# A change to a kernel

A Trainium2 kernel in raw Bass. Each change is traced through the code before it is run; then its result is given, and at the end why.

## The inputs

From the reference program:

~~~python
kernel_name = 'mk_hybrid_d1_jaxref_r8_3cb341'
~~~

The reference program's inputs, by name, type and shape:

~~~text
L0_attn_a_x: float32 [2, 1024, 128]
L0_attn_a_W_q: float32 [1024, 128]
L0_attn_a_W_k: float32 [1024, 128]
L0_attn_a_W_v: float32 [1024, 128]
L0_attn_a_W_o: float32 [128, 1024]
L0_attn_b_W_Iq: float32 [128, 128]
L0_attn_b_W_Ik: float32 [128, 128]
L0_attn_b_W_Iw: float32 [4, 128]
L0_attn_b_gate_bias: float32 [4]
L0_attn_b_head_importance_bias: float32 [16]
L0_attn_b_W_q: float32 [128, 128]
L0_attn_b_W_k: float32 [128, 128]
L0_attn_b_W_v: float32 [128, 128]
L0_attn_b_W_gv: float32 [128, 128]
L0_attn_b_W_go: float32 [128, 128]
L0_attn_b_W_o: float32 [128, 128]
L0_ffn_router_w: float32 [8, 128]
L0_ffn_W1: float32 [8, 128, 512]
L0_ffn_b1: float32 [8, 512]
L0_ffn_W2: float32 [8, 512, 128]
L0_ffn_b2: float32 [8, 128]
~~~

## The kernel

This version passes the check below. Parts that the changes do not touch are left out, as marked.

~~~python
from contextlib import ExitStack
import concourse.bass as bass
import numpy as np
from concourse import mybir
F32 = mybir.dt.float32
BF16 = mybir.dt.bfloat16
I32 = mybir.dt.int32
ALU = mybir.AluOpType
ACT = mybir.ActivationFunctionType
AX_X = mybir.AxisListType.X
P = 128
BATCH, SEQ, D = 2, 1024, 128
TOKENS = BATCH * SEQ
TILES = TOKENS // P
QT = SEQ // P
GROUPS = TILES // 4
# ... lines 17 to 19 left out
HEADS, HD = 16, 8
IDX_HEADS, D_IDX = 4, 32
HPI = HEADS // IDX_HEADS
# ... lines 23 to 25 left out
PAIRS = BATCH * IDX_HEADS
SPLITS = 6
Q_PART = [0, 1, 2, 0, 1, 0]
K_PART = [0, 0, 0, 1, 1, 2]
M_ROWS = 2
STACK = M_ROWS + SPLITS * HD
VW = HD + 1
MASKED = -1.0e30
TAKEN = -3.0e38
FUTURE = -2.0e38
FLOOR = -1.0e38
# ... lines 37 to 42 stand in the diff
EREST = CAP - EROWS
ORDER = [0, 2, 4, 6, 7, 5, 3, 1]
UNITS = [(hi, qt) for hi in range(IDX_HEADS) for qt in ORDER]
# ... lines 46 to 63 left out
EGROUPS = [(0, 512 * g, [P] * 4) for g in range(4)] + [
    (e, TOKENS + (e - 1) * CAP, [P, P, EREST]) for e in range(1, EXPERTS)]
EGROUPS = EGROUPS[4:] + EGROUPS[:4]
ETILE = []
_n = 0
for _g in EGROUPS:
# ... lines 70 to 75 stand in the diff
        self.index, self.engine, self.nth, self.count = {}, [], [], {"act": 0, "dve": 0}
    def add(self, key, engine):
        self.index[key] = len(self.engine)
        self.engine.append(engine)
        self.count[engine] += 1
        self.nth.append(self.count[engine])
    def fill(self, pe, key):
        n = self.index[key]
        if n >= 8:
            pe.wait_ge(self.freed[self.engine[n - 8]], self.nth[n - 8])
        return n % 8
    def read(self, engine, key):
        n = self.index[key]
        engine.wait_ge(self.ready, n + 1)
        return n % 8
def hybrid_block(nc, x, Wq_a, Wk_a, Wv_a, Wo_a, W_Iq, W_Ik, gate_bias, W_q, W_k, W_v, W_gv, W_go, W_o,
                 router_w, W1, b1, W2, b2, rope_cos, rope_sin, out):
    with ExitStack() as ctx:
        def sb(name, shape, dt=F32):
            return ctx.enter_context(nc.sbuf_tensor(name, shape, dt))
        def sem(name):
            return ctx.enter_context(nc.semaphore(name))
        def dram(name, shape, dt=F32):
            return nc.dram_tensor(name, shape, dt, kind="Internal").ap()
        PS = ctx.enter_context(nc.psum_tensor("PS", [P, 8, 512], F32))
        ident = sb("ident", [P, P])
# ... lines 102 to 108 stand in the diff
        X = sb("X", [P, TILES, D])
        XN = sb("XN", [P, TILES, D])
        XNT = sb("XNT", [P, TOKENS])
        stats = sb("stats", [P, TILES, 6])
        meanvar = sb("meanvar", [P, TILES, 2])
        std = sb("std", [P, TILES])
        rstd = sb("rstd", [P, TILES])
        eps = sb("eps", [P, 1])
        big = sb("big", [P, 3, 2048])
        wbT = sb("wbT", [P, 8, P])
        wswT = sb("wswT", [P, 2, P])
        rw = sb("rw", [EXPERTS, P])
        rwT = sb("rwT", [P, EXPERTS])
        b1r = sb("b1r", [EXPERTS * FC, P])
        b1T = sb("b1T", [P, EXPERTS * FC])
        b2r = sb("b2r", [1, EXPERTS * D])
        gbr = sb("gbr", [1, PAIRS])
        neg_gb = sb("neg_gb", [P, PAIRS])
# ... lines 127 to 130 left out
        arena = sb("arena", [P, 15360])
        wa = [arena[:, 1024 * i:1024 * (i + 1)].rearrange("p (c d) -> p c d", d=P) for i in range(4)]
        wb = arena[:, 4096:5120].rearrange("p (c d) -> p c d", d=P)
        wo_t = arena[:, 5120:6144].rearrange("p (c d) -> p c d", d=P)
        XG = arena[:, 0:GTILES * D].rearrange("p (j d) -> p j d", d=D)
# ... lines 136 to 142 stand in the diff
        BIAS = [arena[:, 7168 + 512 * i:7168 + 512 * (i + 1)].bitcast(BF16) for i in range(4)]
        KS = [arena[:, 9216 + 1024 * i:9216 + 1024 * (i + 1)].bitcast(BF16)
              .rearrange("p (a n) -> p a n", a=2) for i in range(2)]
        QSw = [arena[:, 11264 + 2048 * i:11264 + 2048 * (i + 1)] for i in range(2)]
        QS = [v.bitcast(BF16).rearrange("p (a b n) -> p a b n", a=2, b=2) for v in QSw]
# ... lines 148 to 152 left out
        VALL = sb("VALL", [P, PAIRS, QT, HPI, VW])
        OALL = XNT[:, :].rearrange("p (n t c) -> p n t c", n=PAIRS, t=QT)
        GO = big[:, 0, :].rearrange("p (t d) -> p t d", d=D)
# ... lines 156 to 164 stand in the diff
        mh = [sb(f"mh{i}", [P, 2, P], BF16) for i in range(2)]
        rden = sb("rden", [P, HPI])
        lg = sb("lg", [P, TILES, EXPERTS])
        r8a = sb("r8a", [P, TILES, EXPERTS])
        r8b = sb("r8b", [P, TILES, EXPERTS])
        ex = sb("ex", [P, TILES, EXPERTS])
# ... lines 171 to 177 stand in the diff
        pos = sb("pos", [P, TILES], I32)
        XS = dram("XS", [SLOTS, D])
# ... lines 180 to 183 left out
        wa_loaded = [sem(f"wa_loaded{i}") for i in range(4)]
        small_loaded = sem("small_loaded")
        experts_loaded = sem("experts_loaded")
        consts_set = sem("consts_set")
# ... lines 188 to 190 left out
        ps_ready = sem("ps_ready")
        act_freed, dve_freed = sem("act_freed"), sem("dve_freed")
        var_ready, std_ready, xn_ready, xnT_ready = sem("var_ready"), sem("std_ready"), sem("xn_ready"), sem("xnT_ready")
        dve_step = sem("dve_step")
        prepared = sem("prepared")
# ... lines 196 to 208 stand in the diff
        staged_qkv = [sem(f"staged_qkv{s}") for s in range(2)]
        ld_ready, expk_ready, nexp_ready, key_ready, top_step, bias_ready = (
            sem("ld_ready"), sem("expk_ready"), sem("nexp_ready"), sem("key_ready"), sem("top_step"), sem("bias_ready"))
        mx_ready, mx_read, mh_ready, mt_ready, mrow_ready = (
            sem("mx_ready"), sem("mx_read"), sem("mh_ready"), sem("mt_ready"), sem("mrow_ready"))
        key_step, bias_step, mx_step = sem("key_step"), sem("bias_step"), sem("mx_step")
        st_ready, prob_ready, pv_step, ot_ready, ft_ready, fin_step, o_ready = (
            sem("st_ready"), sem("prob_ready"), sem("pv_step"), sem("ot_ready"), sem("ft_ready"), sem("fin_step"), sem("o_ready"))
        o_stored = sem("o_stored")
        LOOP_SEMS = [ld_ready, expk_ready, nexp_ready, key_ready, top_step, bias_ready, mx_ready, mx_read, mh_ready,
                     mt_ready, mrow_ready, key_step, bias_step, mx_step, st_ready, prob_ready, pv_step, ot_ready, ft_ready,
                     fin_step, o_ready, o_stored]
# ... lines 221 to 227 stand in the diff
            for g in range(GROUPS):
                bk.add(("xT", k, g), "act")
# ... lines 230 to 232 left out
        def plan_ffn(f):
            bk.add(("logits", f), "dve")
# ... lines 235 to 240 stand in the diff
                for c in range(FC):
                    bk.add(("h", f, g, c), "act" if c % 2 else "dve")
# ... lines 243 to 246 left out
        for b in range(BATCH):
            bk.add(("G", b), "act")
            for i in range(4):
# ... lines 250 to 267 stand in the diff
        plan_residual(1)
        plan_xt(4)
        plan_ffn(1)
# ... lines 271 to 311 stand in the diff
            sp.dma_start(b1r[:, :], b1.rearrange("e (c p) -> (e c) p", p=P)).then_inc(small_loaded, 16)
            sp.dma_start(b2r[:, :], b2.rearrange("(a e) d -> a (e d)", a=1)).then_inc(small_loaded, 16)
# ... lines 314 to 322 stand in the diff
            whole = SLOTS // P
            sp.dma_start(XS[0:whole * P, :].rearrange("(p j) d -> p (j d)", p=P),
                         arena[:, 8192:8192 + whole * D]).then_inc(slots_zeroed, 16)
            sp.dma_start(XS[whole * P:SLOTS, :], arena[0:SLOTS - whole * P, 8192:8192 + D]).then_inc(slots_zeroed, 16)
# ... lines 327 to 345 left out
            sp.dma_start(rcos, rope_cos).then_inc(rope_loaded, 16)
            sp.dma_start(rsin, rope_sin).then_inc(rope_loaded, 16)
            for o in range(2):
                sp.wait_ge(idx_ready, GROUPS * (o + 1))
# ... lines 350 to 378 stand in the diff
                                 ).then_inc(o_stored, 16)
                sp.wait_ge(o_stored, 16 * IDX_HEADS)
                sp.wait_ge(iter_done, 4 * it + 4)
                sp.sem_inc(iter_seen, 1)
# ... lines 383 to 395 left out
        def _(pool):
            steps = [0]
            def step(ins):
                steps[0] += 1
                ins.then_inc(pool_step, 1)
# ... lines 401 to 406 stand in the diff
                           allow_small_or_imprecise_dtypes=True))
            for e in range(EXPERTS):
                step(pool.memset(pow16[:, e:e + 1], float(16 ** e)))
                step(pool.memset(slot_base[:, e:e + 1], float(TOKENS + (e - 1) * CAP if e else 0)))
# ... lines 411 to 418 stand in the diff
                step(pool.tensor_copy(ident4_b[:, h, :], ident[:, :]))
            settle()
            pool.sem_inc(consts_set, 1)
            pool.memset(arena[:, 8192:8192 + SLOTS // P * D], 0.0).then_inc(arena_zeroed, 1)
# ... lines 423 to 426 left out
            pool.sem_inc(consts_set, 1)
# ... lines 428 to 435 stand in the diff
                pool.wait_ge(scattered, 16 * TILES * (f + 1))
# ... lines 437 to 445 left out
            for s in range(2):
                step(pool.memset(KS[s][0:M_ROWS, :, :], 1.0))
# ... lines 448 to 453 stand in the diff
                    w = P * (qt + 1)
# ... lines 455 to 461 left out
                    pool.affine_select(out=kv[:, w - P:w], in_=kv[:, w - P:w], pattern=[[-1, P]], compare_op=ALU.is_ge,
                                       fill=FUTURE, base=0, channel_multiplier=1).then_inc(key_step, 1)
# ... lines 464 to 487 left out
                pool.sem_inc(iter_done, 1)
                pool.wait_ge(iter_go, it + 1)
                pool.sem_inc(iter_seen, 1)
# ... lines 491 to 518 stand in the diff
            for j, name in enumerate(("AT", "C")):
# ... lines 520 to 537 stand in the diff
                for i in range(4):
                    k = bk.read(act, ("U", b, i))
                    if b == 1 and i == 0:
                        act.wait_ge(ps_ready, bk.index[("M", 0)] + 1)
# ... lines 542 to 547 stand in the diff
                if f == 0:
# ... lines 549 to 552 left out
                for g, (e, s0, rows) in enumerate(EGROUPS):
                    n = sum(rows)
                    for c in range(1, FC, 2):
# ... lines 556 to 558 left out
                        act.activation(H[g % 2][:, c, 0:n], PS[:, k, 0:n], ACT.Relu,
                                       bias=b1T[:, FC * e + c:FC * e + c + 1]).then_inc(act_freed, 1)
# ... lines 561 to 565 left out
                    if rows[-1] < P:
                        act.copy(XG[0:rows[-1], j + full, :], y[0:rows[-1], full, :]).then_inc(h_ready, 1)
                    h_count[0] += 1 + (rows[-1] < P)
                    act.wait_ge(h_ready, h_count[0])
# ... lines 570 to 575 stand in the diff
            for o in range(2):
                for c in range(GROUPS):
                    k = bk.read(act, ("idx", o, c))
# ... lines 579 to 591 stand in the diff
                    hi, qt = UNITS[j]
# ... lines 593 to 639 left out
                act.wait_ge(ft_ready, NU)
# ... lines 641 to 647 stand in the diff
        def _(pe):
# ... lines 649 to 664 stand in the diff
                for a in range(4):
                    ins = pe.transpose(PS[:, k, P * a:P * a + P], wa[3][:, 4 * i + a, :], ident[:, :])
                ins.then_inc(ps_ready, 1)
# ... lines 668 to 715 left out
            def ffn(f, k_ln):
# ... lines 717 to 725 left out
                for g in range(GROUPS):
                    k = bk.fill(pe, ("keyrow", f, g))
                    for a in range(4):
# ... lines 729 to 734 stand in the diff
                    e, s0, rows = EGROUPS[g]
# ... lines 736 to 741 left out
                for g, (e, s0, rows) in enumerate(EGROUPS):
# ... lines 743 to 752 left out
                    for a, r in enumerate(rows):
                        y = PS[0:r, k, D * a:D * a + D]
                        mm(y, ones[0:1, 0:r], b2r[:, D * e:D * e + D], True, False)
# ... lines 756 to 761 stand in the diff
            for o in range(2):
                for c in range(GROUPS):
# ... lines 764 to 777 stand in the diff
            mm(PS[:, 6, 0:P], mh[0][:, 0, :], mh[0][:, 1, :])
            with pe.Fori(0, BATCH) as it:
                def loads(hi):
                    return 2 * it + (hi // 2 + 1)
                def indexer(j):
                    hi, qt = UNITS[j]
# ... lines 784 to 884 left out
        def _(dve):
            steps = [0]
            def step(ins):
                steps[0] += 1
                ins.then_inc(dve_step, 1)
            def settle():
                dve.wait_ge(dve_step, steps[0])
            def do(ins):
                step(ins)
                settle()
# ... lines 895 to 915 left out
            def over_tiles(v):
                return v.unsqueeze(1).to_broadcast([P, TILES, EXPERTS])
            def over_experts(v):
                return v.unsqueeze(2).to_broadcast([P, TILES, EXPERTS])
            def pick(dst, table):
                do(dve.tensor_tensor(r8b[:, :, :], og[:, 0, :, :], table, ALU.mult))
                do(dve.tensor_reduce(dst, r8b[:, :, :], AX_X, ALU.add))
            def ffn(f):
# ... lines 924 to 938 left out
                dve.sem_inc(onehot_ready, 1)
                pick(pw, over_tiles(pow16[:, :]))
                do(dve.tensor_tensor(skey[:, :], prob, pw, ALU.mult))
                dve.sem_inc(skey_ready, 1)
# ... lines 943 to 967 stand in the diff
                for e in range(2, EXPERTS):
# ... lines 969 to 979 stand in the diff
                        n = sum(rows)
# ... lines 981 to 991 left out
                for g in range(GROUPS):
                    xs = X[:, 4 * g:4 * g + 4, :]
                    ins = dve.tensor_tensor(xs, xs, XN[:, 4 * g:4 * g + 4, :], ALU.add)
# ... lines 995 to 1003 left out
            dve.wait_ge(prepared, 9)
# ... lines 1005 to 1039 stand in the diff
                    kv = KEY[j % 3][:, 0:P * (qt + 1)]
                    if r == 0:
# ... lines 1042 to 1057 left out
                def max_parts(j, part):
                    hl = mh[j % 2][:, :, :].rearrange("p a (b c) -> p a b c", b=2)
                    nm = negm[:, :].rearrange("p (a b) -> p a b", a=2)
                    if part == 0:
                        dve.wait_ge(mx_read, MX_BASE[j + 1])
                        if P * (UNITS[j][1] + 1) > 512:
                            ins = dve.tensor_tensor(negm[:, :], mx[:, 0, :], mx[:, 1, :], ALU.min)
# ... lines 1065 to 1144 left out
~~~

## The check

Each version is built for the chip and then run in the instruction-level simulator with its race detector on. The run must end, and the outputs must be finite and agree with the reference within bounds. A version can fail by a data race, a semaphore race, a deadlock, NaN or inf, wrong values, a read of memory that it has not written, or a refusal by the build. The simulator fills memory that was never written with NaN and refuses most reads of bytes that still belong to an earlier tile.

## Change 1, to the kernel above

~~~diff
--- before.py
+++ after.py
@@ -37,6 +37,7 @@
 SINK_KEY = 3.0e38
 EXPERTS, FF = 8, 512
 FC = FF // P
+HALF = TILES // 2
 CAP = 320
 SLOTS = TOKENS + (EXPERTS - 1) * CAP
 EROWS = 2 * P
@@ -70,6 +71,7 @@
     ETILE.append(_n)
     _n += len(_g[2])
 GTILES = _n
+ROPES = [(o, c) for b in range(BATCH) for o in range(2) for c in (2 * b, 2 * b + 1)]
 class Banks:
     def __init__(self, ready, freed):
         self.ready, self.freed = ready, freed
@@ -102,7 +104,8 @@
         ident_b = sb("ident_b", [P, P], BF16)
         ident4_b = sb("ident4_b", [P, HPI, P], BF16)
         ones = sb("ones", [P, P])
-        earlier = sb("earlier", [P, P])
+        later = sb("later", [P, P])
+        ones_b = sb("ones_b", [P, 1], BF16)
         expert_m8 = sb("expert_m8", [P, EXPERTS])
         pow16 = sb("pow16", [P, EXPERTS])
         slot_base = sb("slot_base", [P, EXPERTS])
@@ -136,7 +139,8 @@
         XGT = [arena[:, 4736 + 512 * i:4736 + 512 * (i + 1)] for i in range(2)]
         H = [arena[:, 5760 + 2048 * i:5760 + 2048 * (i + 1)].rearrange("p (f n) -> p f n", f=FC) for i in range(2)]
         KR = arena[:, 9856:9856 + 2048]
-        junk = arena[:, 11904:11904 + 2048]
+        ABOVE = [arena[:, 11904 + 512 * i:11904 + 512 * (i + 1)].bitcast(BF16) for i in range(3)]
+        TIED = [arena[:, 13440 + 64 * i:13440 + 64 * (i + 1)].bitcast(BF16) for i in range(2)]
         EXPK = [arena[:, 1024 * i:1024 * (i + 1)] for i in range(2)]
         KEY = [arena[:, 2048 + 1024 * i:2048 + 1024 * (i + 1)] for i in range(3)]
         PROB = [arena[:, 5120 + 512 * i:5120 + 512 * (i + 1)] for i in range(4)]
@@ -156,9 +160,10 @@
         SG = [sb(f"SG{i}", [P, D]) for i in range(2)]
         rcos = arena[:, 0:1024]
         rsin = arena[:, 1024:2048]
-        rt = [arena[:, 2048 + 512 * i:2048 + 512 * (i + 1)] for i in range(4)]
+        rsum = [arena[:, 2048 + 512 * i:2048 + 512 * (i + 1)] for i in range(3)]
+        rtmp = arena[:, 3584:4096]
         parts = [arena[:, 4096 + 768 * i:4096 + 768 * (i + 1)].bitcast(BF16)
-                 .rearrange("p (a n) -> p a n", a=3) for i in range(2)]
+                 .rearrange("p (a n) -> p a n", a=3) for i in range(3)]
         top8 = sb("top8", [P, 8])
         mx = sb("mx", [P, 2, HPI])
         negm = sb("negm", [P, HPI])
@@ -171,7 +176,6 @@
         og = sb("og", [P, 2, TILES, EXPERTS])
         r1 = sb("r1", [P, 8, TILES])
         skey = sb("skey", [P, TILES])
-        acc = sb("acc", [P, TILES, 3])
         cs = sb("cs", [P, 2, EXPERTS])
         ovr = sb("ovr", [P, EXPERTS])
         ovp = sb("ovp", [P, EXPERTS])
@@ -196,13 +200,17 @@
         g_ready, u_ready, m_ready = sem("g_ready"), sem("u_ready"), sem("m_ready")
         logit_ready, exp_ready, onehot_ready, skey_ready, kr_ready, pos_ready = (
             sem("logit_ready"), sem("exp_ready"), sem("onehot_ready"), sem("skey_ready"), sem("kr_ready"), sem("pos_ready"))
+        above_ready, above_read = sem("above_ready"), sem("above_read")
+        tied_ready, tied_read = sem("tied_ready"), sem("tied_read")
         scattered = sem("scattered")
         group_loaded = [sem(f"group_loaded{g}") for g in range(len(EGROUPS))]
         xgT_ready, h_ready, y_ready, y_stored, gathered = (
             sem("xgT_ready"), sem("h_ready"), sem("y_ready"), sem("y_stored"), sem("gathered"))
         idx_ready, idx_stored = sem("idx_ready"), sem("idx_stored")
         rope_loaded, parts_ready = sem("rope_loaded"), sem("parts_ready")
-        parts_stored = [sem(f"parts_stored{i}") for i in range(2)]
+        parts_stored = [sem(f"parts_stored{i}") for i in range(len(ROPES))]
+        rsum_ready, part0_ready, rest_ready, part1_ready = (
+            sem("rsum_ready"), sem("part0_ready"), sem("rest_ready"), sem("part1_ready"))
         sg_ready, v_ready = sem("sg_ready"), sem("v_ready")
         zero_rows_set, stack_ready = sem("zero_rows_set"), sem("stack_ready")
         staged_idx = [sem(f"staged_idx{s}") for s in range(2)]
@@ -221,7 +229,7 @@
         iter_done, iter_seen, iter_go = sem("iter_done"), sem("iter_seen"), sem("iter_go")
         res_ready, out_stored = sem("res_ready"), sem("out_stored")
         bk = Banks(ps_ready, {"act": act_freed, "dve": dve_freed})
-        PREP = ["wbT0", "wbT1", "small", "woT0", "woT1"] + [f"AT{i}" for i in range(4)] + [f"C{i}" for i in range(4)]
+        PREP = ["woT0", "woT1"] + [f"AT{i}" for i in range(4)] + [f"C{i}" for i in range(4)]
         for k in PREP:
             bk.add(k, "act")
         def plan_xt(k):
@@ -235,6 +243,8 @@
             bk.add(("counts", f), "dve")
             for g in range(GROUPS):
                 bk.add(("keyrow", f, g), "act")
+            for half in range(2):
+                bk.add(("rank", f, half), "dve")
             n = len(EGROUPS)
             bk.add(("gx", f, 0), "dve")
             for g in range(n):
@@ -250,18 +260,20 @@
                 bk.add(("U", b, i), "act")
             bk.add(("M", b), "act")
         plan_residual(0)
+        for k in ("wbT0", "wbT1", "small"):
+            bk.add(k, "act")
         plan_xt(1)
         plan_ffn(0)
         plan_xt(2)
         for o in range(2):
             for c in range(GROUPS):
                 bk.add(("idx", o, c), "act")
-        for o in range(2):
-            for c in range(GROUPS):
-                bk.add(("rope", o, c), "dve")
-                bk.add(("ropesw", o, c), "dve")
-        for t in range(TILES):
-            bk.add(("vg", t), "dve")
+        for o, c in ROPES:
+            bk.add(("rope", o, c), "dve")
+            bk.add(("ropesw", o, c), "dve")
+            if (o, c) == ROPES[len(ROPES) // 2 - 1]:
+                for t in range(TILES):
+                    bk.add(("vg", t), "dve")
         LOOP_START = len(bk.engine)
         loop_free = {e: bk.count[e] for e in ("act", "dve")}
         plan_xt(3)
@@ -271,41 +283,33 @@
         Y_STORES = 16 * sum(1 + (rows[-1] < P) for _, _, rows in EGROUPS)
         LN_AT = {0: 0, 1: 1, 2: 2, 4: 3}
         block = ctx.enter_context(nc.Block())
-        def stage_pair(sp, s, n):
+        stacks = dram("stacks", [BATCH, 2, IDX_HEADS, 2, 2, HD, SPLITS, SEQ], BF16)
+        stacks_by_row = stacks.rearrange("b o n a c d s t -> b o (n a c d) s t")
+        stacks_by_head = stacks.rearrange("b o n a c d s t -> b o n c (d s) a t")
+        idx_by_pair = dram("idx_by_pair", [2, PAIRS, D_IDX, SEQ])
+        STACK_RUNS = [[(0, 3, 0), (3, 2, 0), (5, 1, 0)], [(0, 3, 0), (3, 2, 1), (5, 1, 2)]]
+        VALLf = VALL[:, :, :, :, :].rearrange("p n t h v -> p (n t h v)")
+        def stage_pair(sp, s, b, hi):
+            n = IDX_HEADS * b + hi
             for o, dst in ((0, IQ[s]), (1, IK[s])):
-                sp.dma_start(dst, idx_n[o, n]).then_inc(staged_idx[s], 16)
-            for i in range(SPLITS):
-                for par in range(2):
-                    r = 64 * par + M_ROWS + HD * i
-                    sp.dma_start(QS[s][r:r + HD, :, par, :], part_n[n, 0, Q_PART[i], par]).then_inc(staged_qkv[s], 16)
-                    sp.dma_start(KS[s][r:r + HD, :, :], part_n[n, 1, K_PART[i], par]).then_inc(staged_qkv[s], 16)
+                sp.dma_start(dst, idx_by_pair[o, bass.ds(n, 1)].rearrange("n d t -> (n d) t")).then_inc(staged_idx[s], 16)
             for par in range(2):
                 r = 64 * par
+                for o, dst in ((0, QS[s][:, :, par, :]), (1, KS[s])):
+                    src = stacks_by_head[bass.ds(b, 1), o, hi, par].rearrange("b r a t -> (b r) a t")
+                    sp.dma_start(dst[r + M_ROWS:r + STACK, :, :], src).then_inc(staged_qkv[s], 16)
                 sp.dma_start(QS[s][r:r + M_ROWS, :, par, :], QS[s][r:r + M_ROWS, :, 1 - par, :]).then_inc(staged_qkv[s], 16)
             nv = QT * HPI * VW
             sp.dma_start(VA[s][:, :], VALLf[:, bass.ds(nv * n, nv)]).then_inc(staged_qkv[s], 16)
-        IDX_DMAS, QKV_DMAS = 2, 4 * SPLITS + 2 + 1
-        VALLf = VALL[:, :, :, :, :].rearrange("p n t h v -> p (n t h v)")
-        class Parts:
-            def __getitem__(self, k):
-                n, o, part, par = k
-                if isinstance(n, int):
-                    return parts_by_pair[n, o, part, :, par].rearrange("a d t -> d a t")
-                return parts_by_pair[bass.ds(n, 1), o, part, :, par].rearrange("n a d t -> d (n a) t")
-        class Idx:
-            def __getitem__(self, k):
-                o, n = k
-                if isinstance(n, int):
-                    return idx_by_pair[o, n]
-                return idx_by_pair[o, bass.ds(n, 1)].rearrange("n d t -> (n d) t")
-        part_n, idx_n = Parts(), Idx()
-        parts_by_pair = dram("parts_by_pair", [PAIRS, 2, 3, 2, 2, HD, SEQ], BF16)
-        idx_by_pair = dram("idx_by_pair", [2, PAIRS, D_IDX, SEQ])
+        IDX_DMAS, QKV_DMAS = 2, 7
         @block.sync
         def _(sp):
             xt = x.rearrange("b (t p) d -> p (b t) d", p=P)
             sp.dma_start(X[:, 0:8, :], xt[:, 0:8, :]).then_inc(x_loaded, 16)
             sp.dma_start(X[:, 8:16, :], xt[:, 8:16, :]).then_inc(x_loaded, 16)
+            sp.dma_start(wa[3].rearrange("p c d -> p (c d)"), Wo_a).then_inc(wa_loaded[3], 16)
+            for i, w in enumerate((Wq_a, Wk_a, Wv_a)):
+                sp.dma_start(wa[i], w.rearrange("(c p) d -> p c d", p=P)).then_inc(wa_loaded[i], 16)
             for i, w in enumerate((W_Iq, W_Ik, W_q, W_k, W_v, W_gv, W_go, W_o)):
                 sp.dma_start(wb[:, i, :], w).then_inc(small_loaded, 16)
             sp.dma_start(rw[:, :], router_w).then_inc(small_loaded, 16)
@@ -314,9 +318,6 @@
             for b in range(BATCH):
                 sp.dma_start(gbr[:, b * IDX_HEADS:(b + 1) * IDX_HEADS],
                              gate_bias.rearrange("(a e) -> a e", a=1)).then_inc(small_loaded, 16)
-            sp.dma_start(wa[3].rearrange("p c d -> p (c d)"), Wo_a).then_inc(wa_loaded[3], 16)
-            for i, w in enumerate((Wq_a, Wk_a, Wv_a)):
-                sp.dma_start(wa[i], w.rearrange("(c p) d -> p c d", p=P)).then_inc(wa_loaded[i], 16)
             sp.dma_start(W1s[:, :, :], W1.rearrange("e p f -> p e f")).then_inc(experts_loaded, 16)
             sp.dma_start(W2s[:, :, :, :], W2.rearrange("e (c p) d -> p e c d", p=P)).then_inc(experts_loaded, 16)
             sp.wait_ge(arena_zeroed, 1)
@@ -350,29 +351,30 @@
                 for b in range(BATCH):
                     sp.dma_start(idx_by_pair[o, b * IDX_HEADS:(b + 1) * IDX_HEADS].rearrange("n d t -> (n d) t"),
                                  big[:, o, b * SEQ:(b + 1) * SEQ]).then_inc(idx_stored, 16)
-            for o in range(2):
-                for c in range(GROUPS):
-                    i = GROUPS * o + c
-                    b, t0 = c // 2, (c % 2) * 512
-                    sp.wait_ge(parts_ready, i + 1)
-                    for a in range(3):
-                        for hi in range(IDX_HEADS):
-                            sp.dma_start(parts_by_pair[b * IDX_HEADS + hi, o, a].rearrange("a b d t -> (a b d) t")
-                                         [:, t0:t0 + 512], parts[i % 2][32 * hi:32 * hi + 32, a, :]
-                                         ).then_inc(parts_stored[i % 2], 16)
-            for i in range(2):
-                sp.wait_ge(parts_stored[i], 16 * 12 * GROUPS)
-            sp.wait_ge(idx_stored, 16 * 4)
-            sp.wait_ge(v_ready, TILES)
-            sp.wait_ge(stack_ready, 1)
-            stage_pair(sp, 0, 0)
+            for i, (o, c) in enumerate(ROPES):
+                t0 = (c % 2) * 512
+                sp.wait_ge(parts_ready, i + 1)
+                for s0, n, part in STACK_RUNS[o]:
+                    src = parts[i % 3][:, part:part + n, :]
+                    if n > 1 and o == 1:
+                        src = parts[i % 3][:, part:part + 1, :].to_broadcast([P, n, 512])
+                    sp.dma_start(stacks_by_row[c // 2, o][:, s0:s0 + n, t0:t0 + 512], src).then_inc(parts_stored[i], 16)
+                if i == len(ROPES) // 2 - 1:
+                    sp.wait_ge(idx_stored, 16 * 4)
+                    sp.wait_ge(v_ready, TILES)
+                    sp.wait_ge(stack_ready, 1)
+                    for k in range(i + 1):
+                        sp.wait_ge(parts_stored[k], 16 * len(STACK_RUNS[0]))
+                    stage_pair(sp, 0, 0, 0)
+            for k in range(len(ROPES) // 2, len(ROPES)):
+                sp.wait_ge(parts_stored[k], 16 * len(STACK_RUNS[0]))
             def iteration(it, last):
                 n0 = IDX_HEADS * it
-                stage_pair(sp, 1, n0 + 1)
+                stage_pair(sp, 1, it, 1)
                 for hi in range(IDX_HEADS):
                     if hi < 2 or (hi == 2 and not last):
                         sp.wait_ge(pv_step, KB_BASE[QT * (hi + 1)] * HPI)
-                        stage_pair(sp, hi % 2, n0 + hi + 2)
+                        stage_pair(sp, hi % 2, it + (hi + 2) // IDX_HEADS, (hi + 2) % IDX_HEADS)
                 for hi in range(IDX_HEADS):
                     sp.wait_ge(o_ready, QT * (hi + 1))
                     sp.dma_start(XNT[:, bass.ds(256 * (n0 + hi), 256)], OST[hi][:, :, :].rearrange("p t c -> p (t c)")
@@ -401,6 +403,7 @@
             def settle():
                 pool.wait_ge(pool_step, steps[0])
             step(pool.memset(ones[:, :], 1.0))
+            step(pool.memset(ones_b[:, :], 1.0))
             step(pool.memset(ident[:, :], 0.0))
             step(pool.memset(eps[:, :], LN_EPS))
             step(pool.iota(expert_m8[:, :], [[1, EXPERTS]], base=-EXPERTS, channel_multiplier=0,
@@ -411,8 +414,8 @@
             settle()
             step(pool.affine_select(out=ident[:, :], in_=ident[:, :], pattern=[[-1, P]], compare_op=ALU.not_equal,
                                     fill=1.0, base=0, channel_multiplier=1))
-            step(pool.affine_select(out=earlier[:, :], in_=ones[:, :], pattern=[[-1, P]], compare_op=ALU.is_gt,
-                                    fill=0.0, base=0, channel_multiplier=1))
+            step(pool.affine_select(out=later[:, :], in_=ones[:, :], pattern=[[1, P]], compare_op=ALU.is_gt,
+                                    fill=0.0, base=0, channel_multiplier=-1))
             settle()
             step(pool.tensor_copy(ident_b[:, :], ident[:, :]))
             for h in range(HPI):
@@ -428,8 +431,9 @@
             def move_tokens(f):
                 if f == 0:
                     pool.wait_ge(slots_zeroed, 32)
-                pool.wait_ge(pos_ready, f + 1)
                 for t in range(TILES):
+                    if t % HALF == 0:
+                        pool.wait_ge(pos_ready, 2 * f + t // HALF + 1)
                     pool.indirect_dma_start(out=XS[:, :], out_offset=bass.IndirectOffsetOnAxis(ap=pos[:, t:t + 1], axis=0),
                                             in_=XN[:, t, :], in_offset=None).then_inc(scattered, 16)
                 pool.wait_ge(y_stored, Y_STORES * (f + 1))
@@ -448,6 +452,10 @@
                 step(pool.memset(KS[s][64:64 + M_ROWS, :, :], 1.0))
             settle()
             pool.sem_inc(stack_ready, 1)
+            for i in range(len(ROPES)):
+                pool.wait_ge(part1_ready, i + 1)
+                pool.tensor_tensor(parts[i % 3][:, 2, :], rsum[i % 3], parts[i % 3][:, 1, :], ALU.subtract
+                                   ).then_inc(parts_ready, 1)
             with pool.Fori(0, BATCH) as it:
                 def key(j):
                     hi, qt = UNITS[j]
@@ -491,28 +499,12 @@
             move_tokens(1)
         @block.scalar
         def _(act):
-            def copy_out(key, dst, src, done, func=ACT.Copy, **kw):
-                act.activation(dst, src, func, **kw).then_inc(done, 1)
-            for i in range(2):
-                k = bk.read(act, f"wbT{i}")
-                src = PS[:, k, :].rearrange("p (a d) -> p a d", d=P)
-                act.copy(wbT[:, 4 * i:4 * i + 4, :], src).then_inc(prepared, 1)
-                if i == 0:
-                    for o in range(2):
-                        pr = src[:, 2 + o, :].rearrange("p (c r) -> p c r", r=2)
-                        dw = wswT[:, o, :].rearrange("p (c r) -> p c r", r=2)
-                        act.copy(dw[:, :, 0], pr[:, :, 1]).then_inc(prepared, 1)
-                        act.copy(dw[:, :, 1], pr[:, :, 0]).then_inc(prepared, 1)
-                    act.wait_ge(prepared, 5)
-                else:
-                    act.wait_ge(prepared, 6)
-                act.sem_inc(act_freed, 1)
-            k = bk.read(act, "small")
-            act.copy(rwT[:, :], PS[:, k, 0:EXPERTS]).then_inc(prepared, 1)
-            act.copy(b1T[:, :], PS[:, k, 64:64 + EXPERTS * FC]).then_inc(prepared, 1)
-            act.mul(neg_gb[:, :], PS[:, k, 128:128 + PAIRS], -1.0).then_inc(prepared, 1)
-            act.wait_ge(prepared, 9)
-            act.sem_inc(act_freed, 1)
+            def deviations(k):
+                act.wait_ge(var_ready, k + 1)
+                if k == 0:
+                    act.wait_ge(consts_set, 1)
+                act.activation(std[:, :], meanvar[:, :, 1], ACT.Sqrt, bias=eps[:, 0:1]).then_inc(std_ready, 1)
+            deviations(0)
             for i in range(2):
                 k = bk.read(act, f"woT{i}")
                 act.copy(wo_t[:, 4 * i:4 * i + 4, :], PS[:, k, :].rearrange("p (a d) -> p a d", d=P)).then_inc(act_freed, 1)
@@ -520,18 +512,15 @@
                 for i in range(4):
                     k = bk.read(act, f"{name}{i}")
                     act.copy(big[:, j, 512 * i:512 * i + 512], PS[:, k, :]).then_inc(act_freed, 1)
-            def transposed(k):
-                if k in (0, 1, 2, 4):
-                    act.wait_ge(var_ready, LN_AT[k] + 1)
-                    if k == 0:
-                        act.wait_ge(consts_set, 1)
-                    act.activation(std[:, :], meanvar[:, :, 1], ACT.Sqrt, bias=eps[:, 0:1]).then_inc(std_ready, 1)
+            def transposed(k, norm=True):
+                if norm:
+                    deviations(LN_AT[k])
                 if k == 3:
                     act.wait_ge(xn_ready, TILES * (k + 1))
                 for g in range(GROUPS):
                     b = bk.read(act, ("xT", k, g))
                     act.copy(XNT[:, 512 * g:512 * g + 512], PS[:, b, :]).then_inc(act_freed, 1)
-            transposed(0)
+            transposed(0, False)
             for b in range(BATCH):
                 k = bk.read(act, ("G", b))
                 act.copy(G[:, b, :], PS[:, k, 0:P]).then_inc(act_freed, 1)
@@ -542,6 +531,14 @@
                     act.copy(big[:, 2, 512 * i:512 * i + 512], PS[:, k, :]).then_inc(act_freed, 1)
                 k = bk.read(act, ("M", b))
                 act.mul(M[:, b, :], PS[:, k, 0:P], DK_A ** -0.5).then_inc(act_freed, 1)
+            def values_and_gates():
+                act.wait_ge(idx_stored, 64)
+                for t in range(TILES):
+                    k = bk.read(act, ("vg", t))
+                    act.activation(GO[:, t, :], PS[:, k, 256:384], ACT.Sigmoid).then_inc(sg_ready, 1)
+                    if t >= 2:
+                        act.wait_ge(v_ready, t - 1)
+                    act.activation(SG[t % 2][:, :], PS[:, k, 128:256], ACT.Sigmoid).then_inc(sg_ready, 1)
             def ffn(f):
                 act.wait_ge(logit_ready, f + 1)
                 act.activation(ex[:, :, :], r8a[:, :, :], ACT.Exp).then_inc(exp_ready, 1)
@@ -570,6 +567,26 @@
                     act.sem_inc(act_freed, 1)
                     act.sem_inc(y_ready, 1)
             h_count = [0]
+            for i in range(2):
+                k = bk.read(act, f"wbT{i}")
+                src = PS[:, k, :].rearrange("p (a d) -> p a d", d=P)
+                act.copy(wbT[:, 4 * i:4 * i + 4, :], src).then_inc(prepared, 1)
+                if i == 0:
+                    for o in range(2):
+                        pr = src[:, 2 + o, :].rearrange("p (c r) -> p c r", r=2)
+                        dw = wswT[:, o, :].rearrange("p (c r) -> p c r", r=2)
+                        act.copy(dw[:, :, 0], pr[:, :, 1]).then_inc(prepared, 1)
+                        act.copy(dw[:, :, 1], pr[:, :, 0]).then_inc(prepared, 1)
+                    act.wait_ge(prepared, 5)
+                else:
+                    act.wait_ge(prepared, 6)
+                act.sem_inc(act_freed, 1)
+            k = bk.read(act, "small")
+            act.copy(rwT[:, :], PS[:, k, 0:EXPERTS]).then_inc(prepared, 1)
+            act.copy(b1T[:, :], PS[:, k, 64:64 + EXPERTS * FC]).then_inc(prepared, 1)
+            act.mul(neg_gb[:, :], PS[:, k, 128:128 + PAIRS], -1.0).then_inc(prepared, 1)
+            act.wait_ge(prepared, 9)
+            act.sem_inc(act_freed, 1)
             transposed(1)
             ffn(0)
             transposed(2)
@@ -579,13 +596,17 @@
                     act.copy(big[:, o, 512 * c:512 * c + 512], PS[:, k, :]).then_inc(idx_ready, 1)
                     act.wait_ge(idx_ready, GROUPS * o + c + 1)
                     act.sem_inc(act_freed, 1)
-            act.wait_ge(idx_stored, 64)
-            for t in range(TILES):
-                k = bk.read(act, ("vg", t))
-                act.activation(GO[:, t, :], PS[:, k, 256:384], ACT.Sigmoid).then_inc(sg_ready, 1)
-                if t >= 2:
-                    act.wait_ge(v_ready, t - 1)
-                act.activation(SG[t % 2][:, :], PS[:, k, 128:256], ACT.Sigmoid).then_inc(sg_ready, 1)
+            for i in range(len(ROPES) + 1):
+                if i < len(ROPES):
+                    act.wait_ge(rsum_ready, i + 1)
+                    if i >= 3:
+                        act.wait_ge(parts_stored[i - 3], 16 * len(STACK_RUNS[0]))
+                    act.copy(parts[i % 3][:, 0, :], rsum[i % 3]).then_inc(part0_ready, 1)
+                if i >= 1:
+                    act.wait_ge(rest_ready, i)
+                    act.copy(parts[(i - 1) % 3][:, 1, :], rsum[(i - 1) % 3]).then_inc(part1_ready, 1)
+                if i == len(ROPES) // 2 - 1:
+                    values_and_gates()
             act.wait_ge(dve_freed, loop_free["dve"])
             with act.Fori(0, BATCH) as it:
                 def expk(j):
@@ -641,7 +662,7 @@
                 act.sem_inc(iter_done, 1)
                 act.wait_ge(iter_go, it + 1)
                 act.sem_inc(iter_seen, 1)
-            transposed(3)
+            transposed(3, False)
             transposed(4)
             ffn(1)
         @block.tensor
@@ -649,16 +670,6 @@
             def mm(out_, lhsT, rhs, start=True, stop=True):
                 return pe.matmul(out_, lhsT, rhs, start=start, stop=stop, skip_group_check=True)
             pe.wait_ge(consts_set, 1)
-            pe.wait_ge(small_loaded, 16 * 13)
-            for i in range(2):
-                k = bk.fill(pe, f"wbT{i}")
-                for a in range(4):
-                    ins = pe.transpose(PS[:, k, P * a:P * a + P], wb[:, 4 * i + a, :], ident[:, :])
-                ins.then_inc(ps_ready, 1)
-            k = bk.fill(pe, "small")
-            pe.transpose(PS[:, k, 0:EXPERTS], rw[:, :], ident[0:EXPERTS, 0:EXPERTS])
-            pe.transpose(PS[:, k, 64:64 + EXPERTS * FC], b1r[:, :], ident[0:EXPERTS * FC, 0:EXPERTS * FC])
-            mm(PS[:, k, 128:128 + PAIRS], ones[0:1, :], gbr[:, :]).then_inc(ps_ready, 1)
             pe.wait_ge(wa_loaded[3], 16)
             for i in range(2):
                 k = bk.fill(pe, f"woT{i}")
@@ -729,6 +740,23 @@
                         t = 4 * g + a
                         ins = pe.transpose(PS[:, k, P * a:P * a + P], skey[:, t:t + 1].to_broadcast([P, P]), ident[:, :])
                     ins.then_inc(ps_ready, 1)
+                for half in range(2):
+                    k = bk.fill(pe, ("rank", f, half))
+                    for j in range(TILES):
+                        n = (2 * f + half) * TILES + j
+                        pe.wait_ge(above_ready, n + 1)
+                        for t in range(HALF):
+                            ins = mm(PS[:, k, t:t + 1], ABOVE[n % 3][:, P * t:P * t + P], ones_b[:, :],
+                                     j == 0 and t == 0, j == TILES - 1)
+                        ins.then_inc(above_read, 1)
+                        if j // HALF == half:
+                            m = (2 * f + half) * HALF + j % HALF
+                            pe.wait_ge(tied_ready, m + 1)
+                            t = j % HALF
+                            mm(PS[:, k, t:t + 1], TIED[m % 2], ones_b[:, :], False, False).then_inc(tied_read, 1)
+                    pe.wait_ge(above_read, (2 * f + half + 1) * TILES)
+                    pe.wait_ge(tied_read, (2 * f + half + 1) * HALF)
+                    pe.sem_inc(ps_ready, 1)
                 if f == 0:
                     pe.wait_ge(experts_loaded, 32)
                 def gx(g):
@@ -756,6 +784,16 @@
                         for c in range(FC):
                             ins = mm(y, H[g % 2][:, c, P * a:P * a + r], W2s[:, e, c, :], False, c == FC - 1)
                     ins.then_inc(ps_ready, 1)
+            pe.wait_ge(small_loaded, 16 * 13)
+            for i in range(2):
+                k = bk.fill(pe, f"wbT{i}")
+                for a in range(4):
+                    ins = pe.transpose(PS[:, k, P * a:P * a + P], wb[:, 4 * i + a, :], ident[:, :])
+                ins.then_inc(ps_ready, 1)
+            k = bk.fill(pe, "small")
+            pe.transpose(PS[:, k, 0:EXPERTS], rw[:, :], ident[0:EXPERTS, 0:EXPERTS])
+            pe.transpose(PS[:, k, 64:64 + EXPERTS * FC], b1r[:, :], ident[0:EXPERTS * FC, 0:EXPERTS * FC])
+            mm(PS[:, k, 128:128 + PAIRS], ones[0:1, :], gbr[:, :]).then_inc(ps_ready, 1)
             transposes(1)
             ffn(0, 1)
             transposes(2)
@@ -764,14 +802,14 @@
                     after_act(("xT", 2, c))
                     k = bk.fill(pe, ("idx", o, c))
                     mm(PS[:, k, :], wbT[:, o, :], XNT[:, 512 * c:512 * c + 512]).then_inc(ps_ready, 1)
-            for o in range(2):
-                for c in range(GROUPS):
-                    for name, w in (("rope", wbT[:, 2 + o, :]), ("ropesw", wswT[:, o, :])):
-                        k = bk.fill(pe, (name, o, c))
-                        mm(PS[:, k, :], w, XNT[:, 512 * c:512 * c + 512]).then_inc(ps_ready, 1)
-            for t in range(TILES):
-                k = bk.fill(pe, ("vg", t))
-                mm(PS[:, k, 0:384], XNT[:, P * t:P * t + P], wbT[:, 4:7, :]).then_inc(ps_ready, 1)
+            for i, (o, c) in enumerate(ROPES):
+                for name, w in (("rope", wbT[:, 2 + o, :]), ("ropesw", wswT[:, o, :])):
+                    k = bk.fill(pe, (name, o, c))
+                    mm(PS[:, k, :], w, XNT[:, 512 * c:512 * c + 512]).then_inc(ps_ready, 1)
+                if i == len(ROPES) // 2 - 1:
+                    for t in range(TILES):
+                        k = bk.fill(pe, ("vg", t))
+                        mm(PS[:, k, 0:384], XNT[:, P * t:P * t + P], wbT[:, 4:7, :]).then_inc(ps_ready, 1)
             pe.wait_ge(act_freed, loop_free["act"])
             pe.wait_ge(dve_freed, loop_free["dve"])
             pe.wait_ge(stack_ready, 1)
@@ -943,25 +981,8 @@
                 k = bk.read(dve, ("counts", f))
                 dve.tensor_reduce(cs[:, :, :], PS[:, k, 0:2 * P].rearrange("p (a t e) -> p a e t", a=2, e=EXPERTS),
                                   AX_X, ALU.add).then_inc(dve_freed, 1)
-                do(dve.memset(acc[:, :, :], 0.0))
-                dve.wait_ge(act_freed, bk.nth[bk.index[("keyrow", f, GROUPS - 1)]])
-                for t in range(TILES):
-                    own = skey[:, t:t + 1]
-                    if t:
-                        step(dve.tensor_scalar(junk[:, 0:P * t], KR[:, 0:P * t], own, 0.0, ALU.is_ge, ALU.add,
-                                               accum_out=acc[:, t, 0:1]))
-                        settle()
-                    step(dve.tensor_scalar(junk[:, P * t:TOKENS], KR[:, P * t:TOKENS], own, 0.0, ALU.is_gt, ALU.add,
-                                           accum_out=acc[:, t, 1:2]))
-                    settle()
-                    step(dve.scalar_tensor_tensor(out=junk[:, P * t:P * t + P], in0=KR[:, P * t:P * t + P], scalar=own,
-                                                  in1=earlier[:, :], op0=ALU.is_equal, op1=ALU.mult,
-                                                  accum_out=acc[:, t, 2:3]))
-                    settle()
-                do(dve.tensor_reduce(rin, acc[:, :, :], AX_X, ALU.add))
-                pick(base, over_tiles(cs[:, 1, :]))
-                do(dve.tensor_tensor(rin, rin, base, ALU.subtract))
-                do(dve.tensor_scalar(dropped, rin, float(CAP), None, ALU.is_ge))
+                suffix, diff = pw, over
+                pick(suffix, over_tiles(cs[:, 1, :]))
                 do(dve.tensor_scalar(ovr[:, :], cs[:, 0, :], -float(CAP), 0.0, ALU.add, ALU.max))
                 do(dve.memset(ovp[:, 0:1], 0.0))
                 do(dve.tensor_scalar(ovp[:, 1:2], cs[:, 0, 0:1], -float(CAP), None, ALU.add))
@@ -969,11 +990,38 @@
                     do(dve.tensor_tensor(ovp[:, e:e + 1], ovp[:, e - 1:e], ovr[:, e - 1:e], ALU.add))
                 pick(base, over_tiles(slot_base[:, :]))
                 pick(over, over_tiles(ovp[:, :]))
-                do(dve.tensor_tensor(over, over, base, ALU.subtract))
-                do(dve.tensor_tensor(over, over, dropped, ALU.mult))
-                do(dve.tensor_tensor(base, base, rin, ALU.add))
-                do(dve.tensor_tensor(base, base, over, ALU.add))
-                dve.tensor_copy(pos[:, :], base).then_inc(pos_ready, 1)
+                do(dve.tensor_tensor(diff, over, base, ALU.subtract))
+                for half in range(2):
+                    c0 = HALF * P * half
+                    for j in range(TILES):
+                        n = (2 * f + half) * TILES + j
+                        if n >= 3:
+                            dve.wait_ge(above_read, n - 2)
+                        if j < 2:
+                            dve.wait_ge(act_freed, bk.nth[bk.index[("keyrow", f, 2 * half + 1)]])
+                        own = skey[:, j:j + 1]
+                        cut = min(max(P * (j + 1) - c0, 0), HALF * P)
+                        if cut:
+                            ins = dve.tensor_scalar(ABOVE[n % 3][:, 0:cut], KR[:, c0:c0 + cut], own, None, ALU.is_lt)
+                        if cut < HALF * P:
+                            ins = dve.tensor_scalar(ABOVE[n % 3][:, cut:HALF * P], KR[:, c0 + cut:c0 + HALF * P], own,
+                                                    None, ALU.is_le)
+                        ins.then_inc(above_ready, 1)
+                        if j // HALF == half:
+                            m = (2 * f + half) * HALF + j % HALF
+                            if m >= 2:
+                                dve.wait_ge(tied_read, m - 1)
+                            dve.scalar_tensor_tensor(out=TIED[m % 2], in0=KR[:, P * j:P * j + P], scalar=own,
+                                                     in1=later[:, :], op0=ALU.is_equal, op1=ALU.mult
+                                                     ).then_inc(tied_ready, 1)
+                    k = bk.read(dve, ("rank", f, half))
+                    ts = slice(HALF * half, HALF * half + HALF)
+                    do(dve.tensor_tensor(rin[:, ts], PS[:, k, 0:HALF], suffix[:, ts], ALU.subtract))
+                    dve.sem_inc(dve_freed, 1)
+                    step(dve.scalar_tensor_tensor(out=dropped[:, ts], in0=rin[:, ts], scalar=float(CAP), in1=diff[:, ts],
+                                                  op0=ALU.is_ge, op1=ALU.mult))
+                    do(dve.tensor_tensor(base[:, ts], base[:, ts], rin[:, ts], ALU.add))
+                    dve.tensor_tensor(pos[:, ts], base[:, ts], dropped[:, ts], ALU.add).then_inc(pos_ready, 1)
                 for g in range(-1, len(EGROUPS)):
                     if g >= 0:
                         e, s0, rows = EGROUPS[g]
@@ -1005,35 +1053,41 @@
             ffn(0)
             layer_norm(2)
             dve.wait_ge(rope_loaded, 32)
-            for o in range(2):
-                for c in range(GROUPS):
-                    i = GROUPS * o + c
-                    cols = slice((c % 2) * 512, (c % 2) * 512 + 512)
-                    k = bk.read(dve, ("rope", o, c))
-                    dve.tensor_tensor(rt[0], PS[:, k, :], rcos[:, cols], ALU.mult).then_inc(dve_freed, 1)
-                    k = bk.read(dve, ("ropesw", o, c))
-                    dve.tensor_tensor(rt[1], PS[:, k, :], rsin[:, cols], ALU.mult).then_inc(dve_freed, 1)
-                    dve.wait_ge(dve_freed, bk.nth[bk.index[("ropesw", o, c)]])
-                    do(dve.tensor_tensor(rt[0], rt[0], rt[1], ALU.add))
-                    if i >= 2:
-                        dve.wait_ge(parts_stored[i % 2], 16 * 12 * (i // 2))
-                    pt = parts[i % 2]
-                    do(dve.tensor_copy(pt[:, 0, :], rt[0]))
-                    do(dve.tensor_tensor(rt[0], rt[0], pt[:, 0, :], ALU.subtract))
-                    do(dve.tensor_copy(pt[:, 1, :], rt[0]))
-                    dve.tensor_tensor(pt[:, 2, :], rt[0], pt[:, 1, :], ALU.subtract).then_inc(parts_ready, 1)
-                    dve.wait_ge(parts_ready, i + 1)
-            dve.wait_ge(consts_set, 2)
-            for t in range(TILES):
-                k = bk.read(dve, ("vg", t))
-                dve.wait_ge(sg_ready, 2 * t + 2)
-                b, kb = t // QT, t % QT
-                dve.tensor_tensor(VALL[:, b * IDX_HEADS:(b + 1) * IDX_HEADS, kb, :, 0:HD],
-                                  PS[:, k, 0:P].rearrange("p (n h d) -> p n h d", n=IDX_HEADS, h=HPI),
-                                  SG[t % 2][:, :].rearrange("p (n h d) -> p n h d", n=IDX_HEADS, h=HPI),
-                                  ALU.mult).then_inc(v_ready, 1)
-                dve.wait_ge(v_ready, t + 1)
-                dve.sem_inc(dve_freed, 1)
+            def rotate(i):
+                o, c = ROPES[i]
+                cols = slice((c % 2) * 512, (c % 2) * 512 + 512)
+                if i >= 3:
+                    dve.wait_ge(parts_ready, i - 2)
+                k = bk.read(dve, ("rope", o, c))
+                dve.tensor_tensor(rsum[i % 3], PS[:, k, :], rcos[:, cols], ALU.mult).then_inc(dve_freed, 1)
+                k = bk.read(dve, ("ropesw", o, c))
+                if i:
+                    dve.wait_ge(rsum_ready, i)
+                dve.tensor_tensor(rtmp, PS[:, k, :], rsin[:, cols], ALU.mult).then_inc(dve_freed, 1)
+                dve.wait_ge(dve_freed, bk.nth[bk.index[("ropesw", o, c)]])
+                dve.tensor_tensor(rsum[i % 3], rsum[i % 3], rtmp, ALU.add).then_inc(rsum_ready, 1)
+            def values_and_gates():
+                dve.wait_ge(consts_set, 2)
+                for t in range(TILES):
+                    k = bk.read(dve, ("vg", t))
+                    dve.wait_ge(sg_ready, 2 * t + 2)
+                    b, kb = t // QT, t % QT
+                    dve.tensor_tensor(VALL[:, b * IDX_HEADS:(b + 1) * IDX_HEADS, kb, :, 0:HD],
+                                      PS[:, k, 0:P].rearrange("p (n h d) -> p n h d", n=IDX_HEADS, h=HPI),
+                                      SG[t % 2][:, :].rearrange("p (n h d) -> p n h d", n=IDX_HEADS, h=HPI),
+                                      ALU.mult).then_inc(v_ready, 1)
+                    dve.wait_ge(v_ready, t + 1)
+                    dve.sem_inc(dve_freed, 1)
+            for i in range(len(ROPES) + 1):
+                if i < len(ROPES):
+                    rotate(i)
+                if i >= 1:
+                    dve.wait_ge(part0_ready, i)
+                    dve.wait_ge(rsum_ready, i)
+                    v = rsum[(i - 1) % 3]
+                    dve.tensor_tensor(v, v, parts[(i - 1) % 3][:, 0, :], ALU.subtract).then_inc(rest_ready, 1)
+                if i == len(ROPES) // 2 - 1:
+                    values_and_gates()
             with dve.Fori(0, BATCH) as it:
                 def top(j, r):
                     hi, qt = UNITS[j]
~~~

### Trace

1. The diff in order:
- Constants: HALF=8 and ROPES, eight (o,c) pairs.
- Buffers: `later` and `ones_b` replace `earlier`. `junk` becomes ABOVE x3 and TIED x2. `rt` becomes `rsum` x3 and `rtmp`, `parts` goes to 3 slots, `acc` goes.
- Semaphores: above/tied ready/read, rsum_ready, part0_ready, rest_ready, part1_ready, eight parts_stored.
- Bank plan: wbT/small move after residual 0, two `rank` banks per ffn are added, and vg sits between rope halves.
- SP: new `stacks` DRAM layout, weight DMAs reordered, one staging DMA per half stack.
- Pool: builds `later`, scatters in halves, computes part 2.
- Act: std for layer 0 moves to the front, wbT/small move, parts 0 and 1 are cast here.
- PE: wbT/small move, rank matmuls are added.
- DVE: rank comparisons replace accumulations, and the small vector ops are reordered. `rotate` and `values_and_gates` are added.

2. Arena. GTILES = 16+21 = 37, so XG is 0..4736, XGT 4736..5760, H 5760..9856, KR 9856..11904. ABOVE covers 11904..13440 and TIED 13440..13568, both below 15360. `parts` now covers 4096..6400, over XGT and part of H[0]; these belong to ffn(0), which is over when layer_norm(2) feeds the rope. In f=1 ABOVE lies over QSw (11264..15360). Its writes wait on the keyrow act_freed count, which follows the loop. No overlap appears in the printed lines. The placement of IQ, IK and VA is in left-out lines.

3. Moved preparation. Is rwT or b1T read before it is written? Act runs wbT0, wbT1, small before `transposed(1)`, and waits `prepared` 9 itself. DVE waits `prepared` 9 before ffn(0). The bank plan, PE order and act order agree: residual 0, wbT0, wbT1, small, xT 1. The wb bytes 4096..5120 are not overwritten before ffn(0). Closed.

4. Rank banks. The 8 entries before rank0 are xT2, xT3, logits, counts, keyrow0..3, so its fill waits on xT2, and rank1 waits on xT3. Both are freed long before. DVE frees logits, counts, rank0, rank1, gx0 in plan order. No cycle.

5. Rank accumulation. `j == 0 and t == 0` alone starts the group. The Trainium skill's PSUM page says this clears the bits of the whole bank on the written quadrants, so columns 1..7 overwrite on their first matmul and accumulate later. TIED adds with start False. `pe.sem_inc(ps_ready, 1)` follows waits on above_read and tied_read for every matmul of the half. Closed.

6. Rank values. For half 0, j=0: cut=128, `is_lt` on tile 0, `is_le` on tiles 1..7. For j=8: cut=1024, all `is_lt`. For half 1, j=0: cut=0, all `is_le`; j=15: cut=1024. A tie counts when the owner's tile is earlier. In the same tile `later` keeps c-p>0, the mirror of the old p-c>0. The sums equal the old ranks. `diff`, `dropped` and `pos` give base+rin+(over-base) when rin>=320, as before.

7. ABOVE slots. n=3 waits above_read 1, the read of n=0; n=31 waits 29, the read of 28. TIED m=2 waits tied_read 1. Where cut splits a row, only the second instruction increments above_ready. Is the first one covered? DVE is strict FIFO, so the second's completion covers the first's. Closed.

8. KR reads. j=0 and j=1 wait for keyrow 2*half+1, which covers groups 0,1 or 2,3, exactly the columns read. Pool's first eight scatters wait pos_ready 2f+1, the rest 2f+2, and DVE writes the other pos columns meanwhile. Closed.

9. The start of the new DVE ffn block. `dve.tensor_reduce(cs[:, :, :], PS[:, k, 0:2 * P]...).then_inc(dve_freed, 1)` writes cs. The old next instruction was `do(dve.memset(acc[:, :, :], 0.0))`, whose settle held DVE until the memset, and with it the reduce, had finished. `cs` was read only far later. Now `suffix, diff = pw, over` emits nothing, and `pick(suffix, over_tiles(cs[:, 1, :]))` follows. Is there a wait inside pick before the read? Its first instruction is `dve.tensor_tensor(r8b[:, :, :], og[:, 0, :, :], table, ALU.mult)`, issued first; the settle comes after it. The reduce increments dve_freed, but DVE does not wait on dve_freed here, and the reduce is not counted in dve_step. The lines are contiguous in the diff. So DVE writes cs and the next DVE instruction reads cs[:,1,:] with no semaphore between. The Trainium skill's VectorE page says the DRAIN does not make a same-engine read-after-write safe, with stale reads measured. This is an unordered pair in both ffn(0) and ffn(1).

10. The later reads of cs (`ovr`, `ovp`) come after pick's settles, so only this first read is exposed. The half-loop vector ops: rin is settled by `do`, dropped and base are settled by the next `do`, then pos. Fine.

11. Rope chain. i=3: `rotate` waits parts_ready 1, and act waits parts_stored[0] at 48, three DMAs of 16. rtmp reuse waits rsum_ready i. The subtraction waits part0_ready and rsum_ready. Act casts part1(3) only after values_and_gates, then rotate(4), which needs only parts_ready 2. SP's wait for parts_ready 4 is met. No cycle.

12. Stack order. o=0 parts are 0,1,2,0,1,0 and o=1 parts 0,0,0,1,1,2, matching Q_PART and K_PART. QKV_DMAS = 2*(2+1)+1 = 7. Consistent.

13. Weighing. The only fault found is the removed settle between the cs reduce and its first reader. It stands on every schedule, is reached in ffn(0), and an ordering check should report it before any value comparison. Wrong positions would be the secondary effect. The forecast is a data race on cs.

Verdict before the run: it fails with a data race (chance of passing: 10 in 100).

### Result

The version failed with a data race.

~~~text
RaceCondition: Single-core race (core 0)
READ(cs) without proper synchronization with prior op WRITE(cs) which is DVE instruction #117, but this READ is only synchronized with DVE instructions through #116.
Prior Instruction I-6792 : DVE TensorReduce wait:S[ps_ready]>=39 out=[dt.float32@cs_set:[[16, 128], [1, 16]]] in=[dt.float32@PS_set+3072:[[4096, 128], [128, 2], [1, 8], [8, 16]]] op=AluOpType.add axis=AxisListType.X  update:S[dve_freed]++1
Current Instruction I-6793 : DVE TensorTensor out=[dt.float32@r8b_set:[[128, 128], [1, 128]]] in=[dt.float32@og_set:[[256, 128], [1, 128]], dt.float32@cs_set+8:[[16, 128], [0, 16], [1, 8]]] op=AluOpType.mult  update:S[dve_step]++1
~~~

## Trying a fix

Step 9 found this fault. The message's prior write, DVE instruction #117 (I-6792), is that step's `dve.tensor_reduce` into `cs`, updating `dve_freed`. I-6793 is the first product in `pick`, reading `cs_set+8`, synchronized only through #116. The repair waits for the reduce's own `dve_freed` count.

~~~diff
--- before.py
+++ after.py
@@ -982,4 +982,5 @@
                 dve.tensor_reduce(cs[:, :, :], PS[:, k, 0:2 * P].rearrange("p (a t e) -> p a e t", a=2, e=EXPERTS),
                                   AX_X, ALU.add).then_inc(dve_freed, 1)
+                dve.wait_ge(dve_freed, bk.nth[bk.index[("counts", f)]])
                 suffix, diff = pw, over
                 pick(suffix, over_tiles(cs[:, 1, :]))
~~~

The count of `("counts", f)` is reached only when the reduce completes, so the first product in `pick` then reads settled `cs`, in both ffn calls. Later increments of `dve_freed` follow this wait on DVE, and `rotate` already waits this way, so neither a semaphore race nor a deadlock is expected. The remaining risk is a second fault, hidden so far, in the rank matmuls, the rope chain or the new staging layout. Chance of passing: 77 in 100.

The patched version failed with a data race.

~~~text
RaceCondition: Single-core race (core 0)
WRITE(arena) without proper synchronization with prior op READ(arena) which is Pool instruction #84, but this WRITE is only synchronized with Pool instructions through #82.
Prior Instruction I-552 :  PL TensorTensor wait:S[part1_ready]>=7 out=[dt.bfloat16@arena_set+9216:[[30720, 128], [1, 512]]] in=[dt.float32@arena_set+2048:[[15360, 128], [1, 512]], dt.bfloat16@arena_set+8704:[[30720, 128], [1, 512]]] op=AluOpType.subtract  update:S[parts_ready]++1
[cut]
~~~

### A second try, on top of the first

The run shows the first fault gone and a second one it hid. I-552 waits `part1_ready` 7, so Pool #84 is i=6; it reads `rsum[0]` at word 2048 and `parts[0]` part 1 at word 4352. #82 is i=4: `rotate(7)` waits only `parts_ready` 5, and the scalar engine only `parts_stored[4]`. The writer's line is cut. The likely one is the loop's first write of `KEY[0]` (2048..3072) or `KEY[2]` (4096..5120). The old rope waited `parts_ready` i+1, and all stores preceded `stage_pair`. The change stages pair 0 after half the stores, so nothing holds `KEY` or `PROB` (5120..7168) behind the last readers of `rsum` and `parts` (4096..6400). Pool, scalar and vector engines each need the last three stores complete before `Fori`; those waits also imply `parts_ready` 8 through SP.

~~~diff
--- before.py
+++ after.py
@@ -457,4 +457,6 @@
                 pool.tensor_tensor(parts[i % 3][:, 2, :], rsum[i % 3], parts[i % 3][:, 1, :], ALU.subtract
                                    ).then_inc(parts_ready, 1)
+            for tail in range(len(ROPES) - 3, len(ROPES)):
+                pool.wait_ge(parts_stored[tail], 16 * len(STACK_RUNS[0]))
             with pool.Fori(0, BATCH) as it:
                 def key(j):
@@ -608,4 +610,6 @@
                 if i == len(ROPES) // 2 - 1:
                     values_and_gates()
+            for tail in range(len(ROPES) - 3, len(ROPES)):
+                act.wait_ge(parts_stored[tail], 16 * len(STACK_RUNS[0]))
             act.wait_ge(dve_freed, loop_free["dve"])
             with act.Fori(0, BATCH) as it:
@@ -1090,4 +1094,6 @@
                 if i == len(ROPES) // 2 - 1:
                     values_and_gates()
+            for tail in range(len(ROPES) - 3, len(ROPES)):
+                dve.wait_ge(parts_stored[tail], 16 * len(STACK_RUNS[0]))
             with dve.Fori(0, BATCH) as it:
                 def top(j, r):
~~~

Slots 2, 0 and 1 are last stored at i=5, 6 and 7, and each store follows its Pool subtraction, so all reads of `rsum` and `parts` precede the loop's writes. Each semaphore reaches exactly 48. SP issues these stores without needing anything from the loop, so no cycle forms. The early staging of pair 0 is kept. A further fault may remain in left-out loop lines or in the second `ffn`, where buffers again share the arena. Chance of passing: 74 in 100.

The patched version passed the check.

The run confirms both repairs together; the patched version was not run on a chip. The store waits cure the second race but likely add more order than needed. The second try says "Pool, scalar and vector engines each need" them, a guess at left-out loop lines. They give up overlap between the loop's start and the last three stores, and keep the early staging.

## Why change 1 failed

The rule that decides the first race is in the Trainium skill's VectorE page: the DRAIN does not make a same-engine read-after-write safe, and stale reads were measured on trn2. A chip could therefore take old `cs` values and give wrong token positions; this pair was not run on one. Before the change, `do(dve.memset(acc[:, :, :], 0.0))` and the settles of the rank loop stood between the reduce and the first read.

The second race is one of reuse. Bytes that get a new name still belong to their last reader, so the first write under the new name must be ordered after that read, whether it is an engine's or a store's. Before the change, DVE waited for each `parts_ready` in turn, and `stage_pair` for the first pair followed every store of `parts`. The arena's later users could rest on both.

The trace in hindsight. The forecast was right for the first race, and by the true cause. Step 9 decided it.

Recounted, one sentence of step 2 is false: it says that no overlap appears in the printed lines. The printed `KEY` slots (2048..5120) share bytes with `rsum` and `rtmp` (2048..4096), and `KEY[2]` and `PROB` (5120..7168) share bytes with `parts` (4096..6400). Step 2 compared the new `parts` with the buffers of ffn(0), and not with those of the loop that follows.

Step 13 therefore counted one fault where there were two. Step 11 looked for a cycle in the rope chain and found none, but did not ask what orders the loop's first writes behind its last three entries. The second run stopped on that race, and the patched version, with waits for those stores, passed. Which loop instruction writes there rests on left-out lines.

To carry over. When a change removes or moves a block of VectorE work, list the settles that went with it, and check that each earlier result is still awaited before its first reader on the same engine, above all where its increment goes to another semaphore. When it lets a later phase start earlier, compare the bytes of both phases and find the wait that puts each new write behind the last old reader and the last old writer.
